# A change to a kernel

A Trainium2 kernel in raw Bass. Each change is traced through the code before it is run; then its result is given, and at the end why.

## The inputs

From the reference program:

~~~python
kernel_name = 'mk_gnn_ffn_d1_gnn_r8_6375b1'
~~~

The reference program's inputs, by name, type and shape:

~~~text
x: float32 [1250, 512]
src: int32 [21250]
dst: int32 [21250]
edge_weight: float32 [21250]
L0_gnn_alpha: float32 [1]
L0_gnn_beta: float32 [1]
L0_gnn_sigma: float32 [1]
L0_ffn_W_ih: float32 [4, 2048, 512]
L0_ffn_W_hh: float32 [4, 2048, 512]
L0_ffn_b_ih: float32 [4, 2048]
L0_ffn_b_hh: float32 [4, 2048]
L0_ffn_W_sel: float32 [4, 1536]
L0_ffn_b_sel: float32 [4]
~~~

## The kernel

This version passes the check below. Parts that the changes do not touch are left out, as marked.

~~~python
import concourse.bass as bass
from concourse import mybir
from contextlib import ExitStack
def gnn_then_selected_lstm(
    nc: bass.Bass,
    x: bass.AP,
    src_main: bass.AP,
    src_tail: bass.AP,
    dst_main: bass.AP,
    dst_tail: bass.AP,
    ew_main: bass.AP,
    ew_tail: bass.AP,
    scalars: bass.AP,
    w_ih: bass.AP,
    w_hh: bass.AP,
    b_ih: bass.AP,
    b_hh: bass.AP,
    w_sel_state: bass.AP,
    w_sel_x: bass.AP,
    out: bass.AP,
):
    f32, f16, i32, u32 = mybir.dt.float32, mybir.dt.float16, mybir.dt.int32, mybir.dt.uint32
    ALU, ACT, AX = mybir.AluOpType, mybir.ActivationFunctionType, mybir.AxisListType
    P = 128
    N, D = x.shape
    RT = -(-N // P)
    NP = RT * P
    LAST = N - (RT - 1) * P
    KC = D // P
    S = w_sel_x.shape[2]
    G = 4
    SUB = D // P
    EC = src_main.shape[1]
    ET = src_tail.shape[0]
    NQ = 4
    ECP = -(-(EC + 1) // NQ) * NQ
    NN = NP * NP
    CW = NN // P + 1
    ITERS = 10
    ZC = -(-CW // 4)
    ZEROS = [(z, min(ZC, CW - z)) for z in range(0, CW, ZC)]
    COLS = [(c, min(512, NP - c)) for c in range(0, NP, 512)]
    TB = 64
    BLOCKS = -(-N // TB)
    UNITS = S * 4 * 4
    SG = S * G
    AHEAD = (BLOCKS - 1) * TB
    EPS = 1e-5
    SET = 126
    A, B = 11, 13
    MS, OS = 15, 11
    GATE_SCALE = float(2 ** (A + B + 1))
    PIECES = ((0, 2 * P, 0), (2 * P, P, 3 * P), (3 * P, P, 2 * P))
    WB = 4
    WIT = S * KC * 2 // WB
    adj = [nc.dram_tensor(f"adjacency_{b}", (P * CW,), f32, kind="Internal").ap() for b in range(2)]
    pick_dram = nc.dram_tensor("guessed_sets", (NP,), i32, kind="Internal").ap()
    x1_dram = nc.dram_tensor("x1_rows", (NP, D), f32, kind="Internal").ap()
    ctx = ExitStack()
    with ctx:
        def sb(name, shape, dt, where=ctx):
            return where.enter_context(nc.sbuf_tensor(name, shape, dt))
        def sem(name):
            return ctx.enter_context(nc.semaphore(name))
# ... lines 65 to 86 left out
        with ExitStack() as graph:
            sim = sb("sim", [P, 2, NP], f32, graph)
            X = sb("X", [P, RT, D], f32, graph)
# ... lines 90 to 118 left out
        XB = adj_words[:, 0:RT * D].rearrange("p (t d) -> p t d", t=RT)
        T = adj_words[:, RT * D:2 * RT * D].rearrange("p (t d) -> p t d", t=RT)
        inv_b = sim[:, 0, :]
        adiag = [one[:, q, :] for one, part in ((kdiag, range(NQ)), (same, range(NQ)), (junk, range(2, NQ))) for q in part]
        wring = sb("wring", [P, SUB, KC, P], f32)
        WH = sb("WH", [P, S * KC, 2, 4, D], f16)
# ... lines 125 to 142 left out
        wselT = sb("wselT", [P, 2 * SUB, S], f32)
# ... lines 144 to 151 left out
        ps = ctx.enter_context(nc.psum_tensor("ps", [P, 8, 512], f32))
# ... lines 153 to 211 left out
        proj_out = sem("proj_out")
        whh_in = [sem(f"whh_in{b}") for b in range(WB)]
        whh_scaled = [sem(f"whh_scaled{b}") for b in range(WB)]
        whh_high = [sem(f"whh_high{b}") for b in range(WB)]
        whh_low = [sem(f"whh_low{b}") for b in range(WB)]
        wring_in = [sem(f"wring_in{u}") for u in range(SUB)]
        wring_free = sem("wring_free")
        wcur_set = sem("wcur_set")
        unit_mm = sem("unit_mm")
        unit_out = sem("unit_out")
        rows_in = sem("rows_in")
        hist_free = sem("hist_free")
        h_ready = sem("h_ready")
        owsel_ready = sem("owsel_ready")
        lx_set = sem("lx_set")
        logits_mm = sem("logits_mm")
        lmax_ready = sem("lmax_ready")
        pick_ready = sem("pick_ready")
        scatter_seen = sem("scatter_seen")
        pieces_seen = sem("pieces_seen")
        block_seen = sem("block_seen")
        pick_seen = sem("pick_seen")
        guess_mm = sem("guess_mm")
        settled = sem("settled")
        ogate_mm = sem("ogate_mm")
        oturned = sem("oturned")
        osum_ready = sem("osum_ready")
        otan_ready = sem("otan_ready")
        turned = sem("turned")
        gx_set = sem("gx_set")
        gates_ready = sem("gates_ready")
        acts_ready = sem("acts_ready")
        cprod_ready = sem("cprod_ready")
        osig_ready = sem("osig_ready")
        c_ready = sem("c_ready")
        tanc_ready = sem("tanc_ready")
        h_full = sem("h_full")
        h_high = sem("h_high")
        x1_back = [sem(f"x1_back{b}") for b in range(2)]
        out_mm = sem("out_mm")
        out_sum = sem("out_sum")
        out_done = [sem(f"out_done{b}") for b in range(2)]
        EIT = ECP // NQ
        NCH = len(COLS)
        TQ = [(q, min(4, RT - q)) for q in range(0, RT, 4)]
        NTQ = KC * len(TQ)
        EARLY = 8
        block = ctx.enter_context(nc.Block())
        @block.sync
        def _(sp):
            sp.wait_ge(zero_set, 1)
            sp.dma_start(X[:, 0:RT - 1, :], x[0:(RT - 1) * P, :].rearrange("(t p) d -> p t d", p=P)).then_inc(x_in, 16)
            sp.dma_start(X[0:LAST, RT - 1, :], x[(RT - 1) * P:N, :]).then_inc(x_in, 16)
            sp.wait_ge(zero_set, 2)
            for b in range(2):
                for z0, zn in ZEROS:
                    sp.dma_start(adj[b].rearrange("(p n) -> p n", p=P)[:, z0:z0 + zn], Adj1[:, 0:zn]).then_inc(adj_zeroed, 16)
            for b in range(2):
                sp.wait_ge(scattered[b], 16 * EIT * (NQ // 2))
            rows = [one[0:NN].rearrange("(t p n) -> p t n", p=P, n=NP) for one in adj]
            for r in range(RT):
                sp.dma_start(Adj1[:, r * NP:(r + 1) * NP], rows[0][:, r, :]).then_inc(adj_in[r], 16)
                if r >= 2:
                    sp.wait_ge(adj_sum, r - 1)
                sp.dma_start(sim[:, r % 2, :], rows[1][:, r, :]).then_inc(adj_in[r], 16)
            w_units = w_ih.rearrange("p s g (k u n) -> p s g k u n", k=KC, u=SUB)
            order = [0, 1, 3, 2]
            def load_unit(q, g, u):
                sp.dma_start(wring[:, u, :, :], w_units[:, bass.ds(q % S, 1), order[g], :, u, :].rearrange("p a k n -> p (a k) n")
                             ).then_inc(wring_in[u], 16)
            def load_slice(q, g, k):
                sp.dma_start(wring[:, k, :, :].rearrange("p u n -> p (u n)"),
                             w_ih[:, bass.ds(q, 1), order[g], k * D:(k + 1) * D].rearrange("p a n -> p (a n)")
                             ).then_inc(wring_in[k], 16)
            sp.wait_ge(m_ready, RT)
            for k in range(KC):
                load_slice(sp.snap(0), 0, k)
            sp.wait_ge(x1_ready, 1)
            sp.dma_start(x1_dram.rearrange("(t p) d -> p t d", p=P), X[:, :, :]).then_inc(x1_out, 16)
            for g in range(1, G):
                for k in range(KC):
                    if k < KC - 1:
                        sp.wait_ge(wring_free, g * (KC - 1) + k + 1)
                    else:
                        sp.wait_ge(proj_mm, g * SUB + SUB)
                    load_slice(sp.snap(0), g, k)
            sp.wait_ge(lx_ready, 1)
            sp.dma_start(pick_dram.rearrange("(t p) -> p t", p=P), pick_t[:, :], allow_slow_non_contiguous=True).then_inc(lx_out, 16)
            with sp.Fori(1, S) as q:
                for g in range(G):
                    for k in range(KC):
                        if k < KC - 1:
                            sp.wait_ge(wring_free, sp.snap(q * (G * (KC - 1)) + (g * (KC - 1) + k + 1)))
                        else:
                            sp.wait_ge(proj_mm, sp.snap(q * (G * SUB) + (g * SUB + SUB)))
                        load_slice(q, g, k)
            sp.wait_ge(lx_out, 16)
            sp.dma_start(pick_row[0:1, :], pick_dram.rearrange("(a t) -> a t", a=1)).then_inc(rows_in, 16)
            sp.wait_ge(proj_mm, UNITS + SUB)
            for g in range(G):
                for u in range(SUB):
                    if g > 0:
                        sp.wait_ge(wcur_set, (g - 1) * SUB + u + 1)
                    load_unit(sp.snap(0), g, u)
            with sp.Fori(1, (BLOCKS - 1) * S) as q:
                for g in range(G):
                    for u in range(SUB):
                        sp.wait_ge(wcur_set, sp.snap(q * (G * SUB) + ((g - 1) * SUB + u + 1)))
                        load_unit(q, g, u)
            sp.wait_ge(wcur_set, AHEAD)
            for u in range(SUB):
                sp.wait_ge(wring_in[u], 16 * BLOCKS * SG)
            for t in range(RT):
                b = t % 2
                if t >= 2:
                    sp.wait_ge(out_sum, SUB * (t - 1))
                sp.dma_start(x1_t[:, b, :], x1_dram[t * P:(t + 1) * P, :]).then_inc(x1_back[b], 16)
            for b in range(2):
                sp.wait_ge(out_done[b], 16 * (RT // 2))
        @block.gpsimd
        def _(pool):
            pool.wait_ge(consts, 1)
            pool.affine_select(out=below[:, :], in_=ones[:, :], compare_op=ALU.is_gt, fill=0.0, base=0,
                               pattern=[[-1, P]], channel_multiplier=1).then_inc(masks, 1)
            pool.affine_select(out=not_ident[:, :], in_=ones[:, :], compare_op=ALU.not_equal, fill=0.0, base=0,
                               pattern=[[-1, P]], channel_multiplier=1).then_inc(masks, 1)
            pool.wait_ge(consts, 2)
            pool.affine_select(out=ident[:, :], in_=ident[:, :], compare_op=ALU.not_equal, fill=1.0, base=0,
                               pattern=[[-1, P]], channel_multiplier=1).then_inc(masks, 1)
            pool.iota(dump_i[:, :], pattern=[[0, 1]], base=NN, channel_multiplier=1).then_inc(masks, 1)
            for one in (guess_mm, settled, ogate_mm, gx_set, acts_ready, turned, oturned, cprod_ready, otan_ready, osig_ready):
                pool.sem_inc(one, 1)
            last_word = pool.alloc_register("last_word")
            pool.reg_mov(last_word, P * CW - 1)
            pool.wait_ge(adj_zeroed, 16 * 2 * len(ZEROS))
            for q in range(NQ):
                pool.sem_inc(places_free[q], 1)
            def scatter(q, n):
                pool.wait_ge(places_ready[q], n)
                pool.wait_ge(edge_out[q], n)
                pool.sem_inc(scatter_seen, 1)
                pool.indirect_dma_start(
                    out=adj[q % 2].rearrange("(n a) -> n a", a=1),
                    out_offset=bass.IndirectOffsetOnAxis(ap=where_[:, q, :], axis=0),
                    in_=total[:, q, :], in_offset=None, compute_op=ALU.add,
                    bounds_check=last_word, oob_is_err=True).then_inc(scattered[q % 2], 16)
            def landed(q, n16):
                pool.wait_ge(scattered[q % 2], n16)
                pool.sem_inc(places_free[q], 1)
            scatter(0, 1)
            scatter(1, 1)
            landed(0, 16)
            scatter(2, 1)
            landed(1, 16)
            scatter(3, 1)
            landed(2, 32)
            with pool.Fori(1, EIT) as i:
                n = pool.snap(i + 1)
                before = pool.snap(i * 32)
                first = pool.snap(i * 32 + 16)
                second = pool.snap(i * 32 + 32)
                scatter(0, n)
                landed(3, before)
                scatter(1, n)
                landed(0, first)
                scatter(2, n)
                landed(1, first)
                scatter(3, n)
                landed(2, second)
            landed(3, 32 * EIT)
            def low_part(new, r, n):
                pool.wait_ge(t_high, n)
                pool.tensor_tensor(new[:, 1, r, :], T[:, r, :], new[:, 0, r, :], ALU.subtract).then_inc(t_low, 1)
            for r in range(RT):
                low_part(O_parts[1], r, r + 1)
            with pool.Fori(0, ITERS // 2 - 1) as i:
                for half in range(2):
                    for r in range(RT):
                        low_part(O_parts[half], r, pool.snap(i * (2 * RT) + (RT + half * RT + r + 1)))
            for r in range(RT):
                low_part(O_parts[0], r, (ITERS - 1) * RT + r + 1)
            for b in range(WB):
                pool.sem_inc(whh_low[b], 1)
            with pool.Fori(0, WIT) as i:
                n = pool.snap(i + 1)
                for b in range(WB):
                    j = 2 * (b % 2)
                    chunk = bass.ds(i * (WB // 2) + b // 2, 1)
                    pool.wait_ge(whh_high[b], n)
                    for first, size, to in PIECES:
                        part = pool.tensor_tensor(WH[:, chunk, 1, j:j + 2, to:to + size].rearrange("p a j n -> p (a j) n"),
                                                  wst[:, b, :, first:first + size],
                                                  WH[:, chunk, 0, j:j + 2, to:to + size].rearrange("p a j n -> p (a j) n"),
                                                  ALU.subtract)
                    part.then_inc(whh_low[b], 1)
            pool.wait_ge(rows_in, 16)
            pool.wait_ge(lx_ready, 2)
            def logits_of(t):
                pool.tensor_tensor(lx_now[:, :], lx_t[:, bass.ds(t // P, 1), :].rearrange("p t s -> p (t s)"),
                                   ident[:, bass.ds(t % P, 1)].broadcast_to([P, S]), ALU.mult).then_inc(lx_set, 1)
            logits_of(pool.snap(0))
            def keep_state(t, n):
                pool.wait_ge(h_full, n)
                pool.tensor_copy(hist[:, :, bass.ds(t, 1)].rearrange("p s t -> p (s t)"), hfull[:, :]).then_inc(hist_free, 1)
            def next_logits(t, n):
                pool.wait_ge(logits_mm, n)
                logits_of(pool.snap(t + 1))
            with pool.Fori(0, BLOCKS - 1) as b:
                pool.wait_ge(unit_out, pool.snap(b * TB + 1))
                pool.tensor_copy(xcur[:, :, :], xT[:, :, bass.ds(b * TB + TB, TB)])
                with pool.Fori(0, TB // SUB) as i:
                    for u in range(SUB):
                        t = pool.snap(b * TB + i * SUB + u)
                        n = pool.snap(t + 1)
                        pool.wait_ge(wring_in[u], pool.snap(b * (16 * SG) + i * 16 + (16 * SG + 16)))
                        pool.wait_ge(unit_out, n)
                        pool.sem_inc(pieces_seen, 1)
                        pool.tensor_copy(wcur[:, :, :], wring[:, u, :, :]).then_inc(wcur_set, 1)
                        next_logits(t, n)
                        keep_state(t, n)
            with pool.Fori(AHEAD, N) as t:
                n = pool.snap(t + 1)
                next_logits(t, n)
                keep_state(t, n)
        @block.scalar
        def _(act):
            chain = [0]
            def link(ins):
                chain[0] += 1
                ins.then_inc(a, 1)
                act.wait_ge(a, chain[0])
            act.dma_start(scal[:, :], scalars).then_inc(small_in, 16)
            act.dma_start(biases[:, :], b_ih).then_inc(small_in, 16)
            act.dma_start(bias2[:, :], b_hh).then_inc(small_in, 16)
            act.dma_start(wselx[:, :, :], w_sel_x).then_inc(small_in, 16)
            act.dma_start(wsel[:, :, :], w_sel_state).then_inc(small_in, 16)
            act.wait_ge(edge_ready, 1)
            for tile, main, tail in ((src_i, src_main, src_tail), (dst_i, dst_main, dst_tail), (ew, ew_main, ew_tail)):
                act.dma_start(tile[:, 0:EC], main).then_inc(edges_in, 16)
                act.dma_start(tile[0:ET, EC:EC + 1], tail).then_inc(edges_in, 16)
            act.wait_ge(scal_mm, 2)
            act.activation(ab[:, 0:2], scal_b[:, 0:2], ACT.Exp).then_inc(ab_ready, 1)
            act.activation(ab[:, 2:3], scal_b[:, 2:3], ACT.Exp, scale=-2.0).then_inc(ab_ready, 1)
            def take_root(n, first=0, end=RT):
                act.wait_ge(square_ready, n)
                act.activation(root[:, first:end], square[:, first:end], ACT.Sqrt).then_inc(root_ready, 1)
            take_root(1)
            take_root(2)
            def evacuate_transposes(first):
                for q, (r0, m) in enumerate(TQ):
                    for k in range(KC):
                        i = first + q * KC + k
                        act.wait_ge(trans_mm, i + 1)
                        act.activation(xT[:, k, r0 * P:(r0 + m) * P], ps[:, i % 8, 0:m * P], ACT.Copy).then_inc(trans_out, 1)
            evacuate_transposes(0)
            act.wait_ge(ab_ready, 3)
            for r in range(RT):
                for c, (c0, m) in enumerate(COLS):
                    act.wait_ge(sim_mm, NCH * r + c + 1)
                    act.activation(Adj[:, r, c0:c0 + m], ps[:, 5 + c, 0:m], ACT.Exp,
                                   scale=ab[:, 3:4]).then_inc(sim_exp, 1)
# ... lines 473 to 475 left out
            def high_part(new, r, n):
                act.wait_ge(t_ready, n)
                act.activation(new[:, 0, r, :], T[:, r, :], ACT.Copy).then_inc(t_high, 1)
# ... lines 479 to 492 left out
            def load_half(i, b):
                act.wait_ge(whh_low[b], act.snap(i + 1))
                act.dma_start(wst[:, b, :, :].rearrange("p j n -> p (j n)"),
                              w_v[:, bass.ds(i * (WB // 2) + b // 2, 1), b % 2, :].rearrange("p a n -> p (a n)")).then_inc(whh_in[b], 16)
# ... lines 497 to 519 left out
            def gates_of(t):
                n = act.snap(t + 1)
                act.wait_ge(pick_ready, n)
                act.sem_inc(pick_seen, 1)
                act.reg_load(chosen, pick[0:1, 0:1].bitcast(i32))
                act.reg_alu(chosen, chosen, 23, ALU.logical_shift_right)
                r = act.snap(chosen, min_val=SET + 1, max_val=SET + S)
                act.activation(gx_now[:, :], gxb[:, bass.ds(t % (2 * TB), 1), bass.ds(r * (G * SUB) - (SET + 1) * (G * SUB), G * SUB)].rearrange("p t c -> p (t c)"),
                               ACT.Copy).then_inc(gx_set, 1)
                act.wait_ge(gates_ready, n)
                act.activation(acts[:, 0:3 * SUB], gates[:, :], ACT.Tanh, scale=1.0 / GATE_SCALE).then_inc(acts_ready, 1)
                act.wait_ge(osum_ready, n)
                act.activation(otan[:, :], osum[:, 1, :], ACT.Tanh, scale=1.0 / GATE_SCALE).then_inc(otan_ready, 1)
                act.wait_ge(c_ready, act.snap(n + 1))
                act.activation(tanc[:, :], acts[:, 3 * SUB:4 * SUB], ACT.Tanh, scale=0.5).then_inc(tanc_ready, 1)
                return n
            with act.Fori(0, BLOCKS - 1) as b:
                with act.Fori(0, TB) as i:
                    n = gates_of(act.snap(b * TB + i))
                    act.wait_ge(unit_mm, n)
                    act.activation(gxb[:, bass.ds(((b + 1) % 2) * TB, TB), bass.ds(i, 1)].rearrange("p t c -> p (t c)"), unit_ps, ACT.Identity,
                                   scale=gscale[:, bass.ds(i, 1)], bias=ubias[:, bass.ds(i, 1)]).then_inc(unit_out, 1)
                act.wait_ge(unit_out, act.snap(b * TB + (TB + 1)))
                act.sem_inc(block_seen, 1)
            with act.Fori(AHEAD, N) as t:
                gates_of(t)
# ... lines 546 to 551 left out
        def _(dve):
            chain = [0]
            def link(ins):
                chain[0] += 1
                ins.then_inc(v, 1)
                dve.wait_ge(v, chain[0])
# ... lines 558 to 571 left out
            def inverse_root(to, first=0, end=RT):
                to_c, root_c, newton_c, square_c = (one[:, first:end] for one in (to, root, newton, square))
                roots[0] += 1
                dve.sem_inc(square_ready, 1)
                dve.wait_ge(root_ready, roots[0])
                link(dve.reciprocal(to_c, root_c))
                link(dve.tensor_tensor(newton_c, to_c, to_c, ALU.mult))
                link(dve.tensor_tensor(newton_c, newton_c, square_c, ALU.mult))
                link(dve.tensor_scalar(newton_c, newton_c, -0.5, 1.5, ALU.mult, ALU.add))
                link(dve.tensor_tensor(to_c, to_c, newton_c, ALU.mult))
            def layernorm_scale(first=0, end=RT):
                for r in range(first, end):
                    dve.bn_aggr(mv[:, r, :], stats[:, r, :]).then_inc(v, 1)
                    chain[0] += 1
                dve.wait_ge(v, chain[0])
                link(dve.tensor_scalar(square[:, first:end], mv[:, first:end, 1], EPS, None, ALU.add))
                inverse_root(rstd, first, end)
            def layernorm_stats():
                for r in range(RT):
                    dve.bn_stats(stats[:, r, :], X[:, r, :]).then_inc(v, 1)
                    chain[0] += 1
                dve.wait_ge(v, chain[0])
                layernorm_scale()
# ... lines 595 to 626 left out
                                             op0=ALU.is_equal, op1=ALU.mult, accum_out=earlier[:, b:b + 1]).then_inc(earlier_ready[b], 1)
                for b in range(NQ):
                    dve.wait_ge(earlier_ready[b], n)
                    dve.scalar_tensor_tensor(out=shift[:, b:b + 1], in0=earlier[:, b:b + 1], scalar=1.0, in1=dcol[b],
                                             op0=ALU.min, op1=ALU.mult).then_inc(shift_ready[b], 1)
                for b in range(NQ):
                    dve.wait_ge(total_mm[b], n)
                for b in range(NQ):
                    dve.wait_ge(shift_ready[b], n)
                    dve.wait_ge(places_free[b], n)
                    dve.tensor_tensor(where_[:, b, :], shift[:, b:b + 1], kcol[b], ALU.add).then_inc(places_ready[b], 1)
                    dve.tensor_copy(total[:, b, :], total_ps[b]).then_inc(edge_out[b], 1)
            dve.wait_ge(sim_exp, NCH * RT)
            for r in range(RT):
                blk = Adj[:, r, r * P:(r + 1) * P]
                dve.tensor_tensor(blk, blk, not_ident[:, :], ALU.mult).then_inc(sim_masked, 1)
            for r in range(RT):
                blk = Adj[:, r, r * P:(r + 1) * P]
                dve.wait_ge(sim_masked, r + 1)
                dve.tensor_tensor(blk, blk, ident[:, :], ALU.add).then_inc(diag_set, 1)
            for r in range(RT):
                dve.wait_ge(adj_in[r], 32)
                dve.tensor_tensor(Adj1[:, r * NP:(r + 1) * NP], Adj1[:, r * NP:(r + 1) * NP], sim[:, r % 2, :], ALU.add).then_inc(adj_sum, 1)
                dve.wait_ge(adj_sum, r + 1)
                dve.wait_ge(diag_set, r + 1)
                dve.tensor_tensor(Adj[:, r, :], Adj[:, r, :], Adj1[:, r * NP:(r + 1) * NP], ALU.mult).then_inc(adj_ready, 1)
            dve.wait_ge(deg_mm, 1)
            for r in range(RT):
                link(dve.scalar_tensor_tensor(out=junk[:, 0, :], in0=ps[:, r // 4, (r % 4) * P:(r % 4 + 1) * P], scalar=1.0, in1=ident[:, :],
                                              op0=ALU.mult, op1=ALU.mult, accum_out=den[:, r:r + 1]))
            link(dve.tensor_scalar(den[:, :], den[:, :], ab[:, 0:1], ab[:, 1:2], ALU.mult, ALU.add))
            link(dve.tensor_scalar(den[:, :], den[:, :], ab[:, 0:1], None, ALU.add))
            link(dve.reciprocal(den[:, :], den[:, :]))
            link(dve.tensor_scalar(adn[:, :], den[:, :], ab[:, 0:1], float(2 ** MS), ALU.mult, ALU.mult))
            for r in range(RT):
                dve.tensor_scalar(adiag[r], ident[:, :], adn[:, r:r + 1], None, ALU.mult).then_inc(adiag_set, 1)
            link(dve.tensor_scalar(bdn[:, :], den[:, :], ab[:, 1:2], float(2 ** OS), ALU.mult, ALU.mult))
            dve.wait_ge(arow_mm, RT)
            for c, (c0, m) in enumerate(COLS):
                link(dve.tensor_copy(inv_b[:, c0:c0 + m], ps[:, 4 + c, 0:m]))
            def low_of_m(r):
                dve.wait_ge(m_high, r + 1)
                dve.tensor_tensor(M_parts[:, 1, r, :], Adj[:, r, :], M_parts[:, 0, r, :], ALU.subtract).then_inc(m_low, 1)
            for r in range(RT):
                link(dve.tensor_tensor(Adj[:, r, :], Adj[:, r, :], inv_b, ALU.mult))
                blk = Adj[:, r, r * P:(r + 1) * P]
                dve.scalar_tensor_tensor(out=blk, in0=ident[:, :], scalar=adn[:, r:r + 1], in1=blk,
                                         op0=ALU.mult, op1=ALU.add).then_inc(m_ready, 1)
                if r > 0:
                    low_of_m(r - 1)
            low_of_m(RT - 1)
            dve.wait_ge(m_low, RT)
            for r in range(RT):
                dve.tensor_scalar(T[:, r, :], O0[:, r, :], float(2 ** OS), None, ALU.mult).then_inc(t_ready, 1)
            for r in range(RT):
                link(dve.tensor_scalar(XB[:, r, :], O0[:, r, :], bdn[:, r:r + 1], None, ALU.mult))
            dve.sem_inc(prop_ready, 1)
            def next_rows(r, n):
                dve.wait_ge(prop_mm, n)
                dve.scalar_tensor_tensor(out=T[:, r, :], in0=ps[:, r % 8, :], scalar=float(2.0 ** -MS), in1=XB[:, r, :],
                                         op0=ALU.mult, op1=ALU.add).then_inc(t_ready, 1)
            def finished_rows(r):
                dve.wait_ge(t_ready, ITERS * RT + r + 1)
                link(dve.scalar_tensor_tensor(out=X[:, r, :], in0=T[:, r, :], scalar=float(2.0 ** -OS), in1=X[:, r, :],
                                              op0=ALU.mult, op1=ALU.add))
                link(dve.bn_stats(stats[:, r, :], X[:, r, :]))
            def normalised_rows(first, end):
                layernorm_scale(first, end)
                for r in range(first, end):
                    dve.tensor_scalar(O1[:, r, :], X[:, r, :], mv[:, r, 0:1], rstd[:, r:r + 1], ALU.subtract, ALU.mult).then_inc(y_ready, 1)
            with dve.Fori(0, ITERS - 1) as i:
                for r in range(RT):
                    next_rows(r, dve.snap(i * RT + (r + 1)))
            dve.wait_ge(t_low, ITERS * RT)
            for r in range(RT):
                next_rows(r, (ITERS - 1) * RT + r + 1)
                finished_rows(r)
                if r == EARLY - 1:
                    normalised_rows(0, EARLY)
            dve.sem_inc(x1_ready, 1)
            normalised_rows(EARLY, RT)
            dve.wait_ge(small_in, 16 * 5)
            link(dve.tensor_tensor(biases[:, :], biases[:, :], bias2[:, :], ALU.add))
            bv = biases[:, :].rearrange("p (s g c) -> p s g c", s=S, g=G)
            link(dve.tensor_scalar(bv[:, :, 0:3, :], bv[:, :, 0:3, :], GATE_SCALE / 2, None, ALU.mult))
            link(dve.tensor_scalar(bv[:, :, 3:4, :], bv[:, :, 3:4, :], GATE_SCALE, None, ALU.mult))
            link(dve.tensor_scalar(wsel[:, :, 0:SUB], wsel[:, :, 0:SUB], 0.5, None, ALU.mult))
            link(dve.tensor_scalar(wsel[:, :, SUB:2 * SUB], wsel[:, :, SUB:2 * SUB], 0.5, None, ALU.mult))
            gv = gscale[:, :].rearrange("p (s g c) -> p s g c", s=S, g=G)
            link(dve.memset(gv[:, :, :, :], GATE_SCALE / 2))
            link(dve.memset(gv[:, :, 2:3, :], GATE_SCALE))
            dve.wait_ge(graph_free, 1)
            dve.wait_ge(x1_out, 16)
            uv = ubias[:, :].rearrange("p (s g c) -> p s g c", s=S, g=G)
            link(dve.tensor_copy(uv[:, :, 0:2, :], bv[:, :, 0:2, :]))
            link(dve.tensor_copy(uv[:, :, 2:3, :], bv[:, :, 3:4, :]))
            link(dve.tensor_copy(uv[:, :, 3:4, :], bv[:, :, 2:3, :]))
            dve.wait_ge(lx_mm, 1)
            bsel = scal_b[:, 3:3 + S].rearrange("p (a s) -> p a s", a=1).broadcast_to([P, RT, S])
            link(dve.tensor_tensor(lx_t[:, :, :], ps[:, 0, 0:RT * S].rearrange("p (t s) -> p t s", s=S), bsel, ALU.add))
            link(dve.memset(lx_t[0:1, 0, :], 0.0))
            link(dve.memset(lx_t[0:1, 0, 0:1], 1.0))
            link(dve.tensor_reduce(lx_m[:, :], lx_t[:, :, :], AX.X, ALU.max))
            link(dve.tensor_tensor(lx_w[:, :, :], lx_t[:, :, :], lx_m[:, :].rearrange("p (t a) -> p t a", a=1).broadcast_to([P, RT, S]), ALU.is_ge))
            link(dve.tensor_tensor(lx_w[:, :, :], lx_w[:, :, :], ramp[:, :].rearrange("p (a s) -> p a s", a=1).broadcast_to([P, RT, S]), ALU.mult))
            dve.tensor_reduce(pick_t[:, :], lx_w[:, :, :], AX.X, ALU.max).then_inc(lx_ready, 1)
            dve.sem_inc(proj_out, SUB)
            dve.sem_inc(wring_free, KC - 1)
            dve.sem_inc(proj_mm, SUB)
            with dve.Fori(0, SG) as q:
                for u in range(SUB):
                    unit = dve.snap(q * SUB + u)
                    dve.wait_ge(proj_mm, dve.snap(q * SUB + (SUB + u + 1)))
                    dve.tensor_scalar(gxb[:, 0:TB, bass.ds(unit, 1)].rearrange("p t c -> p (t c)"), ps[:, 4 + u, 0:TB],
                                      gscale[:, bass.ds(unit, 1)], ubias[:, bass.ds(unit, 1)], ALU.mult, ALU.add).then_inc(proj_out, 1)
            for b in range(WB):
                dve.wait_ge(whh_low[b], WIT + 1)
            dve.wait_ge(proj_mm, UNITS + SUB)
            dve.wait_ge(proj_out, UNITS + SUB)
            link(dve.memset(gate_ps, 0.0))
            link(dve.memset(ogate_ps, 0.0))
            link(dve.memset(acts[:, 3 * SUB:4 * SUB], 0.0))
            link(dve.memset(lx_now[:, :], 0.0))
            for s in range(S):
                link(dve.memset(marks[:, s:s + 1], float(2 ** (S - 1 - s))))
            dve.sem_inc(lx_ready, 1)
            link(dve.memset(tanc[:, :], 0.0))
            link(dve.memset(owsel[:, :, :], 0.0))
            link(dve.tensor_copy(wselT[:, :, :], wsel[:, :, :].rearrange("p s c -> p c s")))
            dve.memset(hparts[:, :, :], 0.0).then_inc(h_ready, 1)
            for one in (tanc_ready, h_high, owsel_ready, c_ready, unit_out):
                dve.sem_inc(one, 1)
            dve.sem_inc(hist_free, 2)
            def choose(n):
                dve.wait_ge(logits_mm, n)
                dve.tensor_reduce(lmax[:, :], logit_ps, AX.X, ALU.max).then_inc(lmax_ready, 1)
                dve.wait_ge(lmax_ready, n)
                dve.scalar_tensor_tensor(out=lmark[:, :], in0=logit_ps, scalar=lmax[:, 0:1], in1=marks[:, :],
                                         op0=ALU.is_ge, op1=ALU.mult, accum_out=pick[:, :]).then_inc(pick_ready, 1)
            def cell(m):
                dve.wait_ge(guess_mm, m)
                dve.wait_ge(settled, m)
                dve.tensor_reduce(hsum[:, :], gate_ps.rearrange("p (c q) -> p c q", q=32), AX.X, ALU.add,
                                  apply_transpose=True).then_inc(turned, 1)
                dve.wait_ge(turned, m)
                dve.wait_ge(gx_set, m)
                dve.tensor_tensor(gates[:, :], hsum[:, :], gx_now[:, 0:3 * SUB], ALU.add).then_inc(gates_ready, 1)
                dve.wait_ge(ogate_mm, m)
                dve.tensor_reduce(osum[:, 0, :], ogate_ps.rearrange("p (c q) -> p c q", q=32), AX.X, ALU.add,
                                  apply_transpose=True).then_inc(oturned, 1)
                dve.wait_ge(oturned, m)
                dve.tensor_tensor(osum[:, 1, :], osum[:, 0, :], gx_now[:, 3 * SUB:4 * SUB], ALU.add).then_inc(osum_ready, 1)
                dve.wait_ge(acts_ready, m)
                dve.scalar_tensor_tensor(out=cprod[:, :], in0=acts[:, 0:2 * SUB], scalar=1.0, in1=acts[:, 2 * SUB:4 * SUB],
                                         op0=ALU.add, op1=ALU.mult).then_inc(cprod_ready, 1)
                dve.wait_ge(cprod_ready, m)
                dve.scalar_tensor_tensor(out=acts[:, 3 * SUB:4 * SUB], in0=cprod[:, SUB:2 * SUB], scalar=0.5, in1=cprod[:, 0:SUB],
                                         op0=ALU.mult, op1=ALU.add).then_inc(c_ready, 1)
                dve.wait_ge(otan_ready, m)
                dve.tensor_scalar(osig[:, :], otan[:, :], 1.0, float(2 ** B), ALU.add, ALU.mult).then_inc(osig_ready, 1)
                dve.wait_ge(hist_free, m)
                dve.scalar_tensor_tensor(out=owsel[:, :, :], in0=otan[:, :].rearrange("p (c a) -> p c a", a=1).broadcast_to([P, SUB, S]),
                                         scalar=1.0, in1=wselT[:, SUB:2 * SUB, :], op0=ALU.add, op1=ALU.mult).then_inc(owsel_ready, 1)
                dve.wait_ge(tanc_ready, m)
                dve.wait_ge(osig_ready, m)
                dve.tensor_tensor(hfull[:, :], osig[:, :], tanc[:, :], ALU.mult).then_inc(h_full, 1)
                dve.tensor_tensor(hparts[:, :, 0], osig[:, :], tanc[:, :], ALU.mult).then_inc(h_high, 1)
                dve.wait_ge(h_high, m)
                dve.tensor_tensor(hparts[:, :, 1], hfull[:, :], hparts[:, :, 0], ALU.subtract).then_inc(h_ready, 1)
            choose(1)
            def step(t):
                m = dve.snap(t + 2)
                cell(m)
                choose(m)
            with dve.Fori(0, N - 1) as t:
                step(t)
            cell(N + 1)
            for t in range(RT):
                b = t % 2
                rows = P if t < RT - 1 else LAST
                if t >= 2:
                    dve.wait_ge(out_done[b], 16 * (t // 2))
                dve.wait_ge(x1_back[b], 16 * (t // 2 + 1))
                dve.wait_ge(out_mm, t + 1)
                x1_v = x1_t[0:rows, b, :].rearrange("p (j s q) -> p s j q", j=4, s=SUB)
                out_v = out_t[0:rows, b, :].rearrange("p (j s q) -> p s j q", j=4, s=SUB)
                for s in range(SUB):
                    dve.scalar_tensor_tensor(out=out_v[:, s, :, :],
                                             in0=ps[0:rows, 2 + b, s * P:(s + 1) * P].rearrange("p (j q) -> p j q", j=4),
                                             scalar=float(2.0 ** -(B + 1)), in1=x1_v[:, s, :, :],
                                             op0=ALU.mult, op1=ALU.add).then_inc(out_sum, 1)
        @block.tensor
        def _(pe):
            pe.wait_ge(consts, 1)
            pe.wait_ge(small_in, 16 * 5)
            nc.tensor.matmul(ps[:, 7, 0:3 + S], ones[0:1, :], scal[0:1, :], start=True, stop=True).then_inc(scal_mm, 1)
            pe.wait_ge(masks, 4)
            pe.wait_ge(scal_mm, 2)
            def transposes(src, first, ready, banks_free):
                for q, (r0, m) in enumerate(TQ):
                    if q == 1:
                        banks_free()
                    for k in range(KC):
                        i = first + q * KC + k
                        if i >= 8:
                            pe.wait_ge(trans_out, i - 7)
                        for r in range(r0, r0 + m):
                            if k == 0:
                                pe.wait_ge(ready, r + 1)
                            last = nc.tensor.transpose(ps[:, i % 8, (r - r0) * P:(r - r0 + 1) * P],
                                                       src[:, r, k * P:(k + 1) * P], ident[:, :])
                        last.then_inc(trans_mm, 1)
            transposes(O1, 0, xn_ready, lambda: None)
            pe.wait_ge(trans_out, NTQ)
            def similarity(r, c):
                c0, m = COLS[c]
                if r >= 1:
                    pe.wait_ge(sim_exp, NCH * (r - 1) + c + 1)
                for k in range(KC):
                    last = nc.tensor.matmul(ps[:, 5 + c, 0:m], xT[:, k, r * P:(r + 1) * P],
                                            xT[:, k, c0:c0 + m], start=(k == 0), stop=(k == KC - 1))
                last.then_inc(sim_mm, 1)
            for i in range(EIT):
                for b in range(NQ):
                    pe.wait_ge(kd_ready[b], i + 1)
                    nc.tensor.matmul(key_ps[b], ones[:, :], kdiag[:, b, :], start=True, stop=True).then_inc(kr_ready[b], 1)
                for b in range(NQ):
                    pe.wait_ge(same_ready[b], i + 1)
                    nc.tensor.matmul(total_ps[b], same[:, b, :], ew[:, i * NQ + b:i * NQ + b + 1],
                                     start=True, stop=True).then_inc(total_mm[b], 1)
                if i < RT * NCH:
                    similarity(i // NCH, i % NCH)
            for q in range(NQ):
                pe.wait_ge(edge_out[q], EIT)
            for r in range(RT):
                pe.wait_ge(adj_ready, r + 1)
                for c, (c0, m) in enumerate(COLS):
                    last = nc.tensor.matmul(ps[:, c, 0:m], ones[:, :], Adj[:, r, c0:c0 + m], start=(r == 0), stop=(r == RT - 1))
            last.then_inc(deg_mm, 1)
            for r in range(RT):
                pe.wait_ge(adiag_set, r + 1)
                nc.tensor.matmul(ps[:, 4 + r // 4, (r % 4) * P:(r % 4 + 1) * P], ones[:, :], adiag[r], start=True, stop=True).then_inc(arow_mm, 1)
            pe.wait_ge(prop_ready, 1)
            with pe.Fori(0, ITERS // 2) as i:
                for half in range(2):
                    old = O_parts[1 - half]
                    for r in range(RT):
                        pe.wait_ge(t_ready, pe.snap(i * (2 * RT) + (half * RT + r + RT - (1 if r < RT - 8 else 7))))
                        for c in range(RT):
                            if r == 0:
                                pe.wait_ge(t_low, pe.snap(i * (2 * RT) + (half * RT + c + 1)))
                            for m_part, o_part in ((0, 0), (0, 1), (1, 0)):
                                last = nc.tensor.matmul(ps[:, r % 8, :], M_parts[:, m_part, c, r * P:(r + 1) * P], old[:, o_part, c, :],
                                                        start=(c == 0 and m_part + o_part == 0), stop=(c == RT - 1 and m_part == 1))
                        last.then_inc(prop_mm, 1)
            transposes(O1, NTQ, y_ready, lambda: pe.wait_ge(t_ready, (ITERS + 1) * RT))
            pe.wait_ge(trans_out, 2 * NTQ)
            pe.sem_inc(graph_free, 1)
            for t in range(RT):
                for k in range(KC):
                    last = nc.tensor.matmul(ps[:, 0, t * S:(t + 1) * S], xT[:, k, t * P:(t + 1) * P], wselx[:, k, :],
                                            start=(k == 0), stop=(k == KC - 1))
            last.then_inc(lx_mm, 1)
            with pe.Fori(0, SG) as q:
                for k in range(KC):
                    for u in range(SUB):
                        if u == 0:
                            pe.wait_ge(wring_in[k], pe.snap(q * 16 + 16))
                            pe.sem_inc(pieces_seen, 1)
                        if k == 0:
                            pe.wait_ge(proj_out, pe.snap(q * SUB + (u + 1)))
# ... lines 898 to 904 left out
            def logits(n):
                pe.wait_ge(lx_set, n)
                nc.tensor.matmul(logit_ps, ones[:, 0:1], lx_now[:, :], start=True, stop=False)
                pe.wait_ge(c_ready, n)
                for k in range(SUB):
                    nc.tensor.matmul(logit_ps, acts[:, 3 * SUB + k:3 * SUB + k + 1], wselT[:, k, :], start=False, stop=False)
                pe.wait_ge(tanc_ready, n)
                pe.wait_ge(owsel_ready, n)
                for k in range(SUB):
                    last = nc.tensor.matmul(logit_ps, tanc[:, k:k + 1], owsel[:, k, :], start=False, stop=(k == SUB - 1))
                last.then_inc(logits_mm, 1)
            def cell_products(s, done):
                for k in range(KC):
                    for part in range(2):
                        for j in range(4):
                            last = nc.tensor.matmul(gate_ps[32 * j:32 * j + 2, :], hparts[:, k, :], WH[:, s * KC + k, part, j, 0:3 * P],
                                                    start=(k == 0 and part == 0), stop=(k == KC - 1 and part == 1),
                                                    tile_position=(0, 32 * j))
                last.then_inc(done, 1)
            def output_products(s):
                for k in range(KC):
                    for part in range(2):
                        for j in range(4):
                            last = nc.tensor.matmul(ogate_ps[32 * j:32 * j + 2, :], hparts[:, k, :], WH[:, s * KC + k, part, j, 3 * P:4 * P],
                                                    start=(k == 0 and part == 0), stop=(k == KC - 1 and part == 1),
                                                    tile_position=(0, 32 * j))
                last.then_inc(ogate_mm, 1)
            def of_set(value, work):
                with pe.If_lt(value, SET + 3):
                    with pe.If_lt(value, SET + 2):
                        work(3)
                    with pe.Else():
                        work(2)
                with pe.Else():
                    with pe.If_lt(value, SET + 4):
                        work(1)
                    with pe.Else():
                        work(0)
# ... lines 943 to 945 left out
            pe.wait_ge(rows_in, 16)
            pe.sem_inc(pick_seen, 1)
            pe.reg_load(guess_next, pick_row[0:1, 0:1])
            def step(t, n):
                pe.reg_mov(guess, guess_next)
                def guessed(s):
                    logits(n)
                    pe.wait_ge(h_ready, n)
                    cell_products(s, guess_mm)
                    pe.reg_load(guess_next, pick_row[0:1, bass.ds(t + 1, 1)])
                    pe.wait_ge(pick_ready, n)
                    pe.sem_inc(pick_seen, 1)
                    pe.reg_load(chosen, pick[0:1, 0:1].bitcast(i32))
                    pe.reg_alu(chosen, chosen, 23, ALU.logical_shift_right)
                    with pe.If_eq(chosen, SET + S - s):
                        pe.sem_inc(settled, 1)
                        output_products(s)
                def repeated(s):
                    cell_products(s, settled)
                    output_products(s)
                of_set(guess, guessed)
# ... lines 967 to 985 left out
def kernel(**inputs):
# ... lines 987 to 991 left out
    P, D, S = 128, get["x"].shape[1], get["L0_ffn_W_ih"].shape[0]
# ... lines 993 to 995 left out
    def cut(a):
        return a[:main].reshape(P, main // P), a[main:].reshape(edges - main, 1)
    def by_unit(a):
        a = a.reshape(S, 4, 4, 4, 32)[::-1, order]
        return a.transpose(2, 4, 0, 1, 3).reshape(P, S * 16)
# ... lines 1001 to 1023 left out
    for name, a in arrays.items():
        a = np.ascontiguousarray(a)
        given[f"in_{name}"] = a
        args.append(nc.dram_tensor(f"in_{name}", a.shape, mb.dt.from_np(a.dtype), kind="ExternalInput").ap())
    out = nc.dram_tensor("out_rows", get["x"].shape, mb.dt.from_np(get["x"].dtype), kind="ExternalOutput").ap()
# ... lines 1029 to 1032 left out
~~~

## The check

Each version is built for the chip and then run in the instruction-level simulator with its race detector on. The run must end, and the outputs must be finite and agree with the reference within bounds. A version can fail by a data race, a semaphore race, a deadlock, NaN or inf, wrong values, a read of memory that it has not written, or a refusal by the build. The simulator fills memory that was never written with NaN and refuses most reads of bytes that still belong to an earlier tile.

## Change 1, to the kernel above

~~~diff
--- before.py
+++ after.py
@@ -339,7 +339,8 @@
             pool.affine_select(out=ident[:, :], in_=ident[:, :], compare_op=ALU.not_equal, fill=1.0, base=0,
                                pattern=[[-1, P]], channel_multiplier=1).then_inc(masks, 1)
             pool.iota(dump_i[:, :], pattern=[[0, 1]], base=NN, channel_multiplier=1).then_inc(masks, 1)
-            for one in (guess_mm, settled, ogate_mm, gx_set, acts_ready, turned, oturned, cprod_ready, otan_ready, osig_ready):
+            for one in (guess_mm, settled, ogate_mm, gx_set, acts_ready, turned, oturned, cprod_ready, otan_ready, osig_ready,
+                        h_high, owsel_ready, c_ready, unit_out):
                 pool.sem_inc(one, 1)
             last_word = pool.alloc_register("last_word")
             pool.reg_mov(last_word, P * CW - 1)
@@ -754,8 +755,7 @@
             link(dve.memset(owsel[:, :, :], 0.0))
             link(dve.tensor_copy(wselT[:, :, :], wsel[:, :, :].rearrange("p s c -> p c s")))
             dve.memset(hparts[:, :, :], 0.0).then_inc(h_ready, 1)
-            for one in (tanc_ready, h_high, owsel_ready, c_ready, unit_out):
-                dve.sem_inc(one, 1)
+            dve.sem_inc(tanc_ready, 1)
             dve.sem_inc(hist_free, 2)
             def choose(n):
                 dve.wait_ge(logits_mm, n)
~~~

### Trace

1. The diff, hunk by hunk.
   - Pool hunk: the start-up loop of `pool.sem_inc(one, 1)` gains `h_high, owsel_ready, c_ready, unit_out`. It runs after `iota`, before the edge scatter.
   - Vector hunk: the loop that raised `tanc_ready, h_high, owsel_ready, c_ready, unit_out` after `memset(hparts)` is reduced to `dve.sem_inc(tanc_ready, 1)`. `hist_free` still gets 2.
   - No buffer, shape, bank or index changes. Every count total is the same; what changes is when four semaphores reach 1 and what stands before them.

2. Count check. Each of the four still gets exactly one seed. In `cell(2)`, `dve.wait_ge(h_high, m)` wants 2: one seed plus its own increment on `hparts[:, :, 0]`. Last trip, `cell(N + 1)`: seed plus N. `act.wait_ge(c_ready, act.snap(n + 1))` at n = 1 wants 2, the seed plus one. `act.wait_ge(unit_out, b * TB + (TB + 1))` at b = 0 wants 65, the seed plus 64. No wait is left short, so no deadlock arises from totals.

3. `unit_out`. Does an early seed free Pool too soon? `pool.wait_ge(unit_out, pool.snap(b * TB + 1))` at b = 0 wants 1 and is now met at once. Before it Pool executes `pool.wait_ge(rows_in, 16)` and `pool.wait_ge(lx_ready, 2)`. The second `lx_ready` comes after `dve.wait_ge(proj_out, UNITS + SUB)` and the PSUM memsets, so the projection has finished reading. `xcur` is then copied from `xT`, and `wring_in` gates the `wring` read. ScalarE's first increment follows `unit_mm` 1; the unit products that raise it are in omitted code. The printed lines show no failure here.

4. `h_high`. The only printed wait is in `cell(m)`, on the engine that also raises it. The Pool seed precedes Pool's `logits_of(0)`, whose `lx_set` leads to `logits_mm`, `pick_ready` and the cell, so the seed is there before the value 2 is wanted. Closed.

5. `owsel_ready`. PE waits `tanc_ready` n and then `owsel_ready` n. At n = 1, `tanc_ready` is still raised by VectorE after `link(dve.memset(tanc...))` and `link(dve.memset(owsel...))`; each `link` waits for completion. Those waits therefore still cover the first `tanc` and `owsel` reads. Closed by `dve.sem_inc(tanc_ready, 1)`.

6. `c_ready`. PE at n = 1, in `logits(n)`:
   - `pe.wait_ge(lx_set, n)`, then the `ones`/`lx_now` matmul;
   - `pe.wait_ge(c_ready, n)`, then matmuls reading `acts[:, 3 * SUB + k:...]` and `wselT[:, k, :]`, k = 0..3;
   - only afterwards `tanc_ready`.
   Who writes those bytes? `acts` is zeroed by a linked memset before `dve.sem_inc(lx_ready, 1)`. `lx_ready` 2 releases Pool, which raises `lx_set`; the `acts` read is ordered.

7. `wselT` is written by `link(dve.tensor_copy(wselT[:, :, :], wsel...))`. VectorE's order is: raise `lx_ready` to 2, memset `tanc`, memset `owsel`, copy `wselT`, memset `hparts`, seed. So the copy comes after the signal that leads to `lx_set` 1. Does another wait on PE cover it? `pe.wait_ge(h_ready, n)` follows `logits(n)` inside `guessed`, and `tanc_ready` follows these four matmuls. `rows_in` comes from a DMA on the sync queue that waits for `lx_out`, raised long before. Formerly the `c_ready` seed, after the linked copy, was the edge. Now Pool supplied it before the scatter, and it says nothing about VectorE's copy.

8. Timing of the pair. After `lx_ready` 2, VectorE runs two linked memsets and then the copy, while Pool does one [P, S] multiply and PE one small matmul before reading `wselT`. Either side may come first; nothing orders them. The Trainium skill's architecture page says engines run in parallel and synchronise only through semaphores, and that unsynced concurrent access to the same memory is a real hazard. If PE is early it also reads bytes the copy has not written. Lines 943 to 945 and the driver of `step` are left out; no printed wait closes this.

9. Remaining place: does the seed mix with VectorE's `c_ready` increments? The first of those, in `cell(2)`, needs `guess_mm` 2, which PE raises after its `c_ready` 1 wait. The orders are fixed, so there is no semaphore race of that kind.

10. Weighing. The missing edge between VectorE's `wselT` copy and PE's first `wselT` matmuls exists on every schedule, and the race detector is on. A read of unwritten data depends on timing and ranks behind it. The forecast is a data race on `wselT` at the first `logits(1)`.

Verdict before the run: it fails with a data race (chance of passing: 6 in 100).

### Result

The version failed with a data race.

~~~text
RaceCondition: Single-core race (core 0)
WRITE(wselT) without proper synchronization with prior op READ(wselT) which is PE instruction #3875, but this WRITE is only synchronized with PE instructions through #3873.
Prior Instruction I-4616 :  PE Matmult wait:S[c_ready]>=R[PE_tmp_4611] out=[dt.float32@ps_set+512:[[4096, 1], [1, 4]]] in=[dt.float32@wselT_set:[[32, 128], [1, 4]], dt.float32@acts_set+12:[[16, 128], [1, 1]]] start_tensor_calc=False stop_tensor_calc=False tile_size=(128, 32) tile_position=(0, 0) 
Current Instruction I-2375 : DVE TensorCopy wait:S[v]>=170 out=[dt.float32@wselT_set:[[32, 128], [1, 32]]] in=[dt.float32@wsel_set:[[32, 128], [1, 8], [8, 4]]]  update:S[v]++1
~~~

## Trying a fix

Steps 7 and 8 found it: DVE TensorCopy I-2375 writes `wselT`, while PE Matmult I-4616 reads it behind Pool's `c_ready` seed. The repair must order the copy first; placing it before `dve.sem_inc(lx_ready, 1)` does so and keeps all four moved seeds.

~~~diff
--- before.py
+++ after.py
@@ -751,8 +751,8 @@
             for s in range(S):
                 link(dve.memset(marks[:, s:s + 1], float(2 ** (S - 1 - s))))
+            link(dve.tensor_copy(wselT[:, :, :], wsel[:, :, :].rearrange("p s c -> p c s")))
             dve.sem_inc(lx_ready, 1)
             link(dve.memset(tanc[:, :], 0.0))
             link(dve.memset(owsel[:, :, :], 0.0))
-            link(dve.tensor_copy(wselT[:, :, :], wsel[:, :, :].rearrange("p s c -> p c s")))
             dve.memset(hparts[:, :, :], 0.0).then_inc(h_ready, 1)
             dve.sem_inc(tanc_ready, 1)
~~~

The linked copy now completes before `lx_ready` 2, and Pool's `lx_set` carries that order to PE before its first `wselT` read. `tanc_ready` still covers `tanc` and `owsel`, and `h_ready` covers `hparts`. No count or allocation changes, and the wait on `v` keeps its place in the chain. The remaining risk is an omitted PE wait that relied on the old `unit_out` seed; Pool's wait on `lx_ready` before `wcur_set` likely covers it. Chance of passing: 91 in 100.

The patched version passed the check.

The run confirms the moved copy and, together, all four early seeds; none was tested alone, and the patched version was not run on a chip. The patch cures the fault. It gives up an overlap: `lx_ready` 2, and so Pool's start on the logits, now waits for the copy. Raising `c_ready` on VectorE after the copy would also mend it, at the price of that part of the change. The forecast's remark on an omitted PE wait is a guess at left-out lines. Its clause that the wait on `v` keeps its place is wrong for the copy: that link and its wait now come before those of the `tanc` and `owsel` memsets, while the number of links stays the same.

## Why change 1 failed

Conflicting accesses from two engines need a semaphore path between them. The rule is the checker's, and the Trainium skill's architecture page says the same of engines. Before the change, VectorE raised the first `c_ready` after the copy, and `link` had waited for that copy to complete. On a chip, too, PE may read `wselT` before it is written (not run).

The trace in hindsight. Steps 6 to 8 decided it, and they hold. Step 8 left open which side came first; the message settles that for this run, with the PE read ahead of the DVE write.

Step 5 closed `tanc` and `owsel` by the `tanc_ready` seed, and the patched version still relies on it.

Step 3 left the unit products in omitted code; the patched version keeps `h_high`, `owsel_ready`, `c_ready` and `unit_out` on Pool, so the check accepts those early seeds once the copy stands before `lx_ready` 2.

To carry over. When a semaphore's starting increment moves to another engine, list every access made before the old increment that conflicts with an access behind a wait on it, such as an initialisation and its first read. For each pair find a semaphore path that still orders the two, through the moved increment or through another wait.
